# A change to a kernel

A Trainium2 kernel in raw Bass. Each change is traced through the code before it is run; then its result is given, and at the end why.

## The inputs

From the reference program:

~~~python
kernel_name = 'mk_conv_preact_d4_conv_nhwc768_r4_536b5c'
~~~

The reference program's inputs, by name, type and shape:

~~~text
x: float32 [1, 16, 16, 192]
L0_conv_qkv_w: float32 [192, 576]
L0_conv_qkv_b: float32 [576]
L0_conv_proj_w: float32 [192, 192]
L0_conv_proj_b: float32 [192]
L0_conv_rel_pos_h: float32 [31, 16]
L0_conv_rel_pos_w: float32 [31, 16]
L1_conv_wq: float32 [192, 192]
L1_conv_bq: float32 [192]
L1_conv_wk: float32 [192, 192]
L1_conv_bk: float32 [192]
L1_conv_wv: float32 [192, 192]
L1_conv_bv: float32 [192]
L1_conv_wo: float32 [192, 192]
L1_conv_bo: float32 [192]
L1_conv_attn_biases: float32 [12, 2]
L1_conv_ln1_g: float32 [192]
L1_conv_ln1_b: float32 [192]
L1_conv_ln3_g: float32 [192]
L1_conv_ln3_b: float32 [192]
L1_conv_w1: float32 [192, 768]
L1_conv_b1: float32 [768]
L1_conv_w2: float32 [768, 192]
L1_conv_b2: float32 [192]
L2_conv_registers: float32 [16, 192]
L2_conv_qkv_w: float32 [576, 192]
L2_conv_qkv_b: float32 [576]
L2_conv_out_w: float32 [192, 192]
L2_conv_out_b: float32 [192]
L3_conv_qkv_w: float32 [576, 192]
L3_conv_qkv_b: float32 [576]
L3_conv_proj_w: float32 [192, 192]
L3_conv_proj_b: float32 [192]
L3_conv_rel_pos_h: float32 [63, 16]
L3_conv_rel_pos_w: float32 [63, 16]
~~~

## The kernel

This version passes the check below. Parts that the changes do not touch are left out, as marked.

~~~python
from contextlib import ExitStack
import numpy as np
import concourse.bass as bass
from concourse import mybir
from concourse.alu_op_type import AluOpType as ALU
ACT = mybir.ActivationFunctionType
AX = mybir.AxisListType
F32 = mybir.dt.float32
F32R = mybir.dt.float32r
BF16 = mybir.dt.bfloat16
SIDE = 16
T = SIDE * SIDE
C = 192
CC = 96
NC = C // CC
HD = 16
NH = C // HD
HPC = CC // HD
P = 128
NG = 3
GH = 4
NPR = 6
DMA_WARM = (18, 3, 0, 8)
EARLY = 2
AFTER_MAXIMA = (8, 9)
MOVED_AFTER = {0: (2,), 3: (4, 6), 6: (8,), 7: (10,)}
NREG = 16
FF = 768
FM = FF // P
KEY0 = NREG
REG1 = KEY0 + T
KW = REG1 + 32
REACH = (SIDE // 2 + 3) * SIDE
WINDOW = NREG + REACH
GN_GROUP = C // 32
GN_EPS = 1e-5
LN_EPS = 1e-5
NREL = 2 * SIDE - 1
QK_SCALE = HD ** -0.5
MASKED = -2.0 ** 100
LAYERS = 4
REL_LAYERS = (0, 3)
TURNED = HD // 2 * HPC
KEYS_AT = 64
PACKED = KEYS_AT + TURNED
Q2 = NG * P
BLOCKS = 7
FREE = P - BLOCKS * HD
Q_HIGH, Q_LOW, Q_AGAIN, ROW_HIGH, COL_HIGH, ROW_LOW, COL_LOW = range(BLOCKS)
VEC = {name: 2 * n for n, name in enumerate(
    [f"bk{l}" for l in range(LAYERS)] + ["bkp"]
    + [f"{v}{l}" for l in range(LAYERS) for v in ("bq", "bo")] + ["bqp", "ln1g", "ln1b", "ln3g", "ln3b", "b2"])}
SCALED = ("w0", "w2", "w1", "wp", "w3")
def build(nc, a, out):
    with ExitStack() as ctx:
        def sb(name, shape, dt=F32):
            return ctx.enter_context(nc.sbuf_tensor(name, shape, dt))
        def key_column(l):
            return Q2 if l in REL_LAYERS else C
        def rows_of(stack, block, first=0, last=T):
            return stack[FREE + block:P:BLOCKS, :, first:last]
        def ps(name, shape):
            return ctx.enter_context(nc.psum_tensor(name, shape, F32))
        X = sb("X", [CC, NC, T])
        XN = sb("XN", [CC, NC, T])
        FL = sb("FL", [CC, NC, T])
        DV = sb("DV", [CC, NC, T])
        SQ = sb("SQ", [CC, NC, T])
        EPS = sb("EPS", [P, 1])
        ONES = sb("ONES", [1, P])
        VE = sb("VE", [CC, T])
        Y0 = sb("Y0", [CC, T])
        YN = sb("YN", [CC, T])
        QF = sb("QF", [CC, NC, T])
        KF = sb("KF", [CC, NC, T])
        QH = sb("QH", [CC, NC, T], F32R)
        QL = sb("QL", [CC, NC, T], F32R)
        KH = sb("KH", [CC, NC, T], F32R)
        KL = sb("KL", [CC, NC, T], F32R)
        QHL = sb("QHL", [P, NG, T], F32R)
        RF = {part: sb(f"RF{part}", [TURNED, NC, T]) for part in "qk"}
        RH = sb("RH", [P, NG, T], F32R)
        RL = sb("RL", [P, NG, T], F32R)
        QS = [sb(f"QS{i}", [P, NH, T], F32R) for i in range(2)]
        KS = sb("KS", [P, NH, KW], F32R)
        VX = sb("VX", [P, 2, NH, 32])
        VR = sb("VR", [P, NH, 32])
        PR = sb("PR", [P, NPR, 2 * T])
        PG = [sb(f"PG{i}", [P, T]) for i in range(2)]
        NM = [sb(f"NM{i}", [P, 2, P], F32R) for i in range(2)]
        TURNED_U = sb("TURNED_U", [P, T // 32, 32])
        TURNED_O = sb("TURNED_O", [P, T // 32, 32])
        RD = sb("RD", [P, T // 32, 1])
        O = [sb(f"O{i}", [P, T]) for i in range(NG)]
        SUMS = sb("SUMS", [CC, NC, 2])
        SQUARED = sb("SQUARED", [CC, NC, T])
        GM = sb("GM", [CC, NC, 2])
        GT = sb("GT", [CC, 6, NC])
        WQKV = [sb(f"WQKV{l}", [CC, NC, key_column(l) + 2 * C]) for l in range(LAYERS)]
        WP = sb("WP", [CC, NC, NC * PACKED])
        WO = [sb(f"WO{l}", [P, NG, C]) for l in range(LAYERS)]
        VB = sb("VB", [P, LAYERS, C])
# ... lines 103 to 105 left out
        VECS = sb("VECS", [PACKED, 2 * len(VEC)])
        QBIAS = sb("QBIAS", [P, len(REL_LAYERS), NG])
        RELT = sb("RELT", [P, 4, GH * 32])
        RELH = sb("RELH", [P, 4, GH * 32], F32R)
        RELL = sb("RELL", [P, 4, GH * 32], F32R)
        ROPE = sb("ROPE", [PACKED, 2, T])
        GAVG = sb("GAVG", [CC, CC])
        ONESC = sb("ONESC", [CC, CC])
        HOT = sb("HOT", [P, T])
        PCOL = sb("PCOL", [P, 3])
        ABT = sb("ABT", [P, 2, NH])
        ABH = sb("ABH", [P, 2, NH], F32R)
        ABL = sb("ABL", [P, 2, NH])
        ABS = sb("ABS", [P, 3, NH])
        REGT = sb("REGT", [CC, NC, P])
        KRF = sb("KRF", [CC, NC, NREG])
        KRH = sb("KRH", [CC, NC, NREG], F32R)
        KRL = sb("KRL", [CC, NC, NREG], F32R)
        VRB = sb("VRB", [P, C])
        WARM = sb("WARM", [P, 512], BF16)
        IDF = sb("IDF", [P, P])
        IDR = sb("IDR", [P, P], F32R)
        RINGS = [[ps(f"RING{r}{i}", [P, 512]) for i in range(2)] for r in range(2)]
        PA = ps("PA", [P, 512])
        PB = ps("PB", [P, 512])
        PC = [ps(f"PC{i}", [P, 512]) for i in range(2)]
        def hidden(m):
            return PR[:, m // 2, m % 2 * T:(m % 2 + 1) * T]
        RING_OF = {"q": 1, "w": 1, "vr": 1, "r": 1, "e": 1, "f": 1}
        MAXIMA = [PB, RINGS[0][1], RINGS[0][0]]
        def ring_order(l):
            found = [("q", l, 0), ("w", l, 0)] if l in REL_LAYERS else []
            found += [("vr", 0, 0)] if l == 0 else []
            for h in range(NH):
                if l == 2 and h in (EARLY, GH, NH - 2):
                    found.append(("r", l, h // GH))
                if h not in AFTER_MAXIMA:
                    found.append(("e", l, h))
            if l == 1:
                found += [("f", l, m) for m in range(FM // 2)]
            return found
        def readers(kind, l, i):
            return {"e": [("probs", i + 1)], "r": [("reg probs", i + 1)],
                    "f": [("hid", 2 * i + 2)], "q": [("ql", NG)], "w": [("rel l", 4)], "vr": [("vr", 1)]}[kind]
        uses = [[], []]
        for l in range(LAYERS):
            for use in ring_order(l):
                uses[RING_OF[use[0]]].append(use)
        number = {use: n for ring in uses for n, use in enumerate(ring)}
        def rel_bank(l, w, b):
            if w == 0:
                return PC[b]
            return slot("w", l, 0) if b else PA
        def rel_psum(l, w, b):
            terms = rel_bank(l, w, b)[0:64, 0:NG * P]
            if w == 0:
                return terms.rearrange("p (r g c) -> p g r c", r=SIDE // 2, g=NG)
            return terms.rearrange("p (c g r) -> p g r c", c=SIDE // 2, g=NG)
        def q_psum(l, g):
            return PA[:, g * T:(g + 1) * T] if g < 2 else slot("q", l, 0)[:, 0:T]
        def chunk_psum(part, l, i):
            bank = PA if part == "q" else PB
            if l not in REL_LAYERS:
                return (PC[part == "k"] if i else bank)[0:CC, 0:T]
            return bank[0:CC, i * T:(i + 1) * T]
        def swapped_rows(part):
            return slice(KEYS_AT, PACKED) if part == "k" else slice(0, TURNED)
        def swapped_psum(i):
            return (PC[0] if i else PA)[0:PACKED, T:2 * T]
        def rel_part(tile, w, b):
            if w == 0:
                return tile[0:64, :, :].rearrange("p g (b r c) -> p b g r c", b=2, r=SIDE // 2)[:, b]
            return tile[64:128, :, :].rearrange("p g (r b c) -> p b g r c", r=SIDE, b=2)[:, b]
        def reach(l, k):
            if l != 2:
                return slice(0, T)
            return slice(T - REACH, T) if k else slice(0, REACH)
        def half(tile, l, k):
            n = REACH if l == 2 else T
            return tile[:, k * n:(k + 1) * n]
        def exponents(l, h):
            return RINGS[0][h % 2] if h in AFTER_MAXIMA else slot("e", l, h)
        def slot(*use):
            return RINGS[RING_OF[use[0]]][number[use] % 2]
        loads = [("x", X, "xT"), ("gavg", GAVG, "gavg"), ("vecs", VECS, "vecs"), ("w0", WQKV[0], "w0"),
                 ("qbias", QBIAS, "qbias"), ("relt", RELT, "relt"), ("vb", VB, "vb"), ("w2", WQKV[2], "w2"), ("regt", REGT, "regt")]
        loads += [("pcol", PCOL, "pcol"), ("wo0", WO[0], "wo0"),
# ... lines 193 to 197 left out
        names = [f"{name} loaded" for name, _, _ in loads + later_loads]
        names += ["ident", "backgrounds", "warm", "keys zero", "act chain", "dve chain", "pool chain", "hot rows",
                  "zero rows", "kr psum", "kr f", "kr parts", "kr stack", "vr psum", "vr", "ab cols",
                  "ab rows", "mask rows", "k scaled", "rel hi", "rel lo", "idr", "rows clear", "stored", "hid psum", "hid", "ff psum"]
        signals = {name: {l: count for l in range(LAYERS)} for name, count in {
            "squares": NC, "gstats": 1, "ve": 1, "gm": 1, "y0": 1, "xn": 2,
            "v psum": 1, "k stack": 3 * 16, "max psum": NH, "max": NH, "v": 2, "early psum": 1, "early": 1, "mt psum": NG, "mt": NH // 2 - 1,
            "scores": NH, "probs": NH, "pv": NH, "o": NG, "y psum": 1}.items()}
        signals |= {name: {l: NC for l in range(LAYERS)} for name in ("kh", "kl")}
        signals |= {"q psum": {0: NG, 1: NC, 2: NC, 3: NG}, "k psum": {0: 1, 1: NC, 2: NC, 3: 1},
                    "turned": {1: 4 * NC}, "qf": {1: NC}, "kf": {1: NC},
                    "qh": {0: NG, 1: NC, 2: NC, 3: NG}, "ql": {0: NG, 1: NC, 2: NC, 3: NG},
                    "q stack": {l: (7 if l in REL_LAYERS else 3) * 16 for l in range(LAYERS)}, "later heads": {l: 6 * 16 for l in (1, 2)}}
        signals |= {"x": {l: 3 * NC if l == 1 else NC for l in range(LAYERS)}, "sums": {0: 1}}
        signals |= {name: {l: count for l in REL_LAYERS} for name, count in {
            "rel psum": 4, "rel h": 4, "rel l": 4, "second heads": 7 * 16, "third heads": 7 * 16}.items()}
        signals |= {name: {t: count for t in (1, 3)} for name, count in {
            "ln mean": 1, "dev": 2, "sq": 2, "ln var psum": 1, "ln ve": 1, "ln ln": 1, "ln y0": 1, "ln t": 2, "ni": 2}.items()}
        signals |= {name: {2: NG} for name in ("reg psum", "reg probs")}
        signals |= {name: {1: 0} for name in ("kr f", "vr", "hid")}
        names += [name for name in signals if name not in names]
        sems = {name: ctx.enter_context(nc.semaphore(name.replace(" ", "_"))) for name in names}
        def sem(name):
            return sems[name]
        def upto(name, l, count):
            return sems[name], sum(c for k, c in signals[name].items() if k < l) + count
        def loaded(eng, *what):
            for name in what:
                eng.wait_ge(sem(f"{name} loaded"), 16)
        def vec(name, i, rows=slice(0, CC)):
            return VECS[rows, VEC[name] + i:VEC[name] + i + 1]
        block = ctx.enter_context(nc.Block())
        @block.sync
        def _(sync):
            def load(wanted):
                for name, tile, src in wanted:
                    dst = tile[:, :, :] if len(tile.shape) == 3 else tile[:, :]
                    sync.dma_start(dst, a[src]).then_inc(sem(f"{name} loaded"), 16)
            load(loads)
            for l in range(LAYERS):
                def move(signal, stack, src, done, count=None):
                    sync.wait_ge(*upto(signal, l, count or signals[signal][l]))
                    sync.dma_start(stack.bitcast(F32), src.bitcast(F32)).then_inc(sem(done), 16)
                queries = QS[l % 2]
                if l == 1:
# ... lines 243 to 254 left out
                def move_group(signal, block, src, g, count):
                    move(signal, rows_of(queries, block)[:, g * GH:(g + 1) * GH], src[:, g, :],
                         ("q stack", "second heads", "third heads")[g], count)
                def high_queries(g):
                    for block in (Q_AGAIN, Q_HIGH):
                        move_group("qh", block, QHL[0:64], g, g + 1)
                def low_queries(g):
                    move_group("ql", Q_LOW, QHL[64:128], g, g + 1)
# ... lines 263 to 275 left out
                if l == 0:
                    sync.wait_ge(*upto("third heads", 0, 7 * 16))
                    load(later_loads)
            sync.wait_ge(*upto("x", 3, NC))
# ... lines 280 to 282 left out
        def _(pool):
# ... lines 284 to 294 left out
            for block in (ROW_HIGH, COL_HIGH, ROW_LOW, COL_LOW):
                pool.dma_start(rows_of(KS, block, KEY0, REG1),
                               a["hot"][FREE + block:P:BLOCKS, None, :].to_broadcast([HD, NH, T])).then_inc(sem("hot rows"), 16)
            pool.dma_start(KS[0:FREE, :, KEY0:REG1 + NREG], a["ones"]).then_inc(sem("zero rows"), 16)
            pool.dma_start(QS[0][0:FREE, :, :], a["zeros"]).then_inc(sem("zero rows"), 16)
            loaded(pool, "vecs")
            key_biases = VECS[:, 0:2 * (LAYERS + 1)]
            g.tensor_scalar(key_biases, key_biases, QK_SCALE, None, ALU.mult).then_inc(sem("k scaled"), 1)
            pool.wait_ge(sem("k scaled"), 1)
            def scale_keys(name, w, first=C):
                loaded(pool, name)
                g.tensor_scalar(w[:, :, first:first + C], w[:, :, first:first + C], QK_SCALE, None, ALU.mult)\
                    .then_inc(sem("k scaled"), 1)
                pool.wait_ge(sem("k scaled"), 2 + SCALED.index(name))
            scale_keys("w0", WQKV[0], Q2)
            for n, (tile, value) in enumerate((
                    (ONES[:, :], 1.0), (VX[:, :, :, :], 1.0), (NM[0][:, :, :].bitcast(F32), 0.0),
                    (NM[1][:, :, :].bitcast(F32), 0.0), (ONESC[:, :], 1.0 / C), (EPS[:, :], LN_EPS), (VR[:, :, :], 0.0))):
                g.memset(tile, value).then_inc(sem("backgrounds"), 1)
                pool.wait_ge(sem("backgrounds"), n + 1)
            scale_keys("w2", WQKV[2])
            for l in range(LAYERS):
                if l >= 2:
                    pool.wait_ge(*upto("scores", l - 2, NH))
                    g.memset(QS[l % 2][0:GH, :, :].bitcast(F32), 0.0).then_inc(sem("rows clear"), 1)
                if l == 0:
                    pool.wait_ge(sem("ab cols"), 1)
                    loaded(pool, "hot")
                    for h in range(NH):
                        g.tensor_scalar(QS[1][:, h, :], HOT[:, :], ABS[:, 2, h:h + 1], ABS[:, 1, h:h + 1], ALU.mult, ALU.add).then_inc(sem("ab rows"), 1)
                        pool.wait_ge(sem("ab rows"), h + 1)
                    scale_keys("w1", WQKV[1])
                    loaded(pool, "wp")
                    for m in range(NC):
                        keys = WP[:, :, m * PACKED + KEYS_AT:(m + 1) * PACKED]
                        ins = g.tensor_scalar(keys, keys, QK_SCALE, None, ALU.mult)
                        if m < NC - 1:
                            ins.then_inc(sem("pool chain"), 1)
# ... lines 333 to 336 left out
                if l == 1:
                    pool.wait_ge(sem("kr parts"), 2)
                    for col in (0, REG1):
                        for block, src in ((Q_HIGH, KRH), (Q_LOW, KRH), (Q_AGAIN, KRL)):
                            for i in range(NC):
                                pool.dma_start(rows_of(KS, block, col, col + NREG)[:, i * HPC:(i + 1) * HPC], src[:, i, :])\
                                    .then_inc(sem("kr stack"), 16)
                    pool.wait_ge(*upto("scores", 0, NH))
                    for block in (ROW_HIGH, COL_HIGH, ROW_LOW, COL_LOW):
                        pool.dma_start(rows_of(QS[0], block), a["mask"][FREE + block:P:BLOCKS, None, :].to_broadcast([HD, NH, T]))\
# ... lines 347 to 352 left out
        def _(act):
            n = [0]
            def link(ins):
                n[0] += 1
                ins.then_inc(sem("act chain"), 1)
                act.wait_ge(sem("act chain"), n[0])
            A = nc.scalar.activation
            def rel_parts():
                loaded(act, "relt")
                A(RELH[:, :, :], RELT[:, :, :], ACT.Copy).then_inc(sem("rel hi"), 1)
            def squares(l):
                if l == 0:
                    loaded(act, "x")
                for i in range(NC):
                    if l:
                        act.wait_ge(*upto("x", l - 1, signals["x"][l - 1] - NC + i + 1))
                    A(SQUARED[:, i, :], X[:, i, :], ACT.Square, accum_out=SUMS[:, i, 1:2]).then_inc(sem("squares"), 1)
            def rsqrt_gn(l):
                act.wait_ge(*upto("ve", l, 1))
                link(A(GT[:, 1, :], GT[:, 0, :], ACT.Ln))
                A(GT[:, 2, :], GT[:, 1, :], ACT.Exp, scale=-0.5).then_inc(sem("y0"), 1)
            def layer_norm(t):
                for i in range(NC):
                    act.wait_ge(*upto("dev", t, i + 1))
                    A(SQ[:, i, :], DV[:, i, :], ACT.Square).then_inc(sem("sq"), 1)
                act.wait_ge(*upto("ln var psum", t, 1))
                A(Y0[:, :], PB[0:CC, 0:T], ACT.Ln, bias=EPS[0:CC, :]).then_inc(sem("ln ln"), 1)
                act.wait_ge(*upto("ln ln", t, 1))
                A(Y0[:, :], Y0[:, :], ACT.Exp, scale=-0.5).then_inc(sem("ln y0"), 1)
                g, b = ("ln1g", "ln1b") if t == 1 else ("ln3g", "ln3b")
                for i in range(NC):
                    act.wait_ge(*upto("ln t", t, i + 1))
                    A(XN[:, i, :], SQ[:, i, :], ACT.Identity, bias=vec(b, i), scale=vec(g, i))\
                        .then_inc(sem("ni"), 1)
            def k_high(l, i):
                act.wait_ge(*upto("k psum", l, i + 1 if l == 2 else 1))
                A(KH[:, i, :], chunk_psum("k", l, i), ACT.Identity, bias=vec(f"bk{l}", i)).then_inc(sem("kh"), 1)
            def move_keys(l):
                act.wait_ge(*upto("kh", l, 1))
                for block in (Q_HIGH, Q_LOW):
                    act.dma_start(rows_of(KS, block, KEY0, REG1)[:, 0:HPC].bitcast(F32), KH[:, 0, :].bitcast(F32))\
                        .then_inc(sem("k stack"), 16)
            def queries_keys(l):
                if l == 1:
                    for i in range(NC):
                        act.wait_ge(*upto("qf", 1, i + 1))
                        A(QH[:, i, :], QF[:, i, :], ACT.Copy).then_inc(sem("qh"), 1)
                        act.wait_ge(*upto("kf", 1, i + 1))
                        A(KH[:, i, :], KF[:, i, :], ACT.Copy).then_inc(sem("kh"), 1)
                        if i == 0:
                            move_keys(l)
                if l == 2:
                    for i in range(NC):
# ... lines 406 to 409 left out
                        if i == 0:
                            move_keys(l)
                if l in REL_LAYERS:
                    if l == 0:
                        loaded(act, "qbias")
                    for g in range(NG):
                        act.wait_ge(*upto("q psum", l, max(g + 1, 2)))
                        A(QHL[:, g, :], q_psum(l, g), ACT.Identity, bias=QBIAS[:, REL_LAYERS.index(l), g:g + 1])\
                            .then_inc(sem("qh"), 1)
                if l in REL_LAYERS:
                    for i in range(NC):
                        k_high(l, i)
                    for w in range(2):
                        for b in range(2):
                            act.wait_ge(*upto("rel psum", l, 2 * w + b + 1))
                            A(rel_part(RH, w, b), rel_psum(l, w, b), ACT.Copy).then_inc(sem("rel h"), 1)
            def value_columns(l):
                act.wait_ge(*upto("v psum", l, 1))
                if l == 0:
                    act.wait_ge(sem("backgrounds"), 2)
                for c in range(2):
                    A(VX[:, c, :, 0:HD], RINGS[0][0][:, c * C:(c + 1) * C].rearrange("p (h d) -> p h d", h=NH),
                      ACT.Copy).then_inc(sem("v"), 1)
            def early_maxima(l):
                act.wait_ge(*upto("early psum", l, 1))
                A(QS[l % 2][0:GH, 0:2, :], PA[0:GH, None, 0:T].to_broadcast([GH, 2, T]), ACT.Copy).then_inc(sem("early"), 1)
            def maxima(l, first):
                act.wait_ge(*upto("mt psum", l, first // GH + 1))
                A(QS[l % 2][0:GH, first:first + 2, :], PA[0:GH, None, 0:T].to_broadcast([GH, 2, T]), ACT.Copy)\
                    .then_inc(sem("mt"), 1)
            def probs(l, h):
                act.wait_ge(*upto("scores", l, h + 1))
                if h >= NPR:
                    act.wait_ge(*upto("pv", l, h - NPR + 1))
                n = 2 * (REACH if l == 2 else T)
                A(PR[:, h % NPR, 0:n], exponents(l, h)[:, 0:n], ACT.Exp).then_inc(sem("probs"), 1)
            def reg_probs(l, g):
                act.wait_ge(*upto("reg psum", l, g + 1))
                if g >= 2:
                    act.wait_ge(*upto("pv", l, GH * (g - 1)))
                A(PG[g % 2][:, :], slot("r", l, g)[:, 0:T], ACT.Exp).then_inc(sem("reg probs"), 1)
            act.preload_act_table_set("natural_log_exp_and_others")
            for l in range(LAYERS):
# ... lines 453 to 460 left out
                value_columns(l)
                if l == 0:
                    act.wait_ge(sem("kr psum"), 1)
                    for i in range(NC):
                        A(KRF[:, i, :], RINGS[0][1][0:CC, i * NREG:(i + 1) * NREG], ACT.Identity,
                          bias=vec("bk2", i)).then_inc(sem("kr f"), 1)
                early_maxima(l)
                for h in range(NH):
                    if l == 2 and h in (EARLY, GH, NH - 2):
                        reg_probs(l, h // GH)
                    probs(l, h)
                    for first in MOVED_AFTER.get(h, ()):
                        maxima(l, first)
                if l == 1:
                    layer_norm(3)
                    act.preload_act_table_set("gelu_and_others")
                    loaded(act, "b1")
                    for m in range(FM):
                        act.wait_ge(sem("hid psum"), m // 2 + 1)
# ... lines 480 to 483 left out
        def _(dve):
            n = [0]
            def link(ins):
                n[0] += 1
                ins.then_inc(sem("dve chain"), 1)
                dve.wait_ge(sem("dve chain"), n[0])
            V = nc.vector
            def selectors():
                dve.wait_ge(sem("ident"), 1)
                V.tensor_copy(IDR[:, :], IDF[:, :]).then_inc(sem("idr"), 1)
            def rel_parts():
                dve.wait_ge(sem("rel hi"), 1)
                V.tensor_tensor(RELL[:, :, :], RELT[:, :, :], RELH[:, :, :].bitcast(F32), ALU.subtract)\
                    .then_inc(sem("rel lo"), 1)
            def bias_cols():
                loaded(dve, "abt", "pcol")
                r = slice(0, P)
                link(V.tensor_copy(ABH[r], ABT[r]))
                link(V.tensor_tensor(ABL[r], ABT[r], ABH[r].bitcast(F32), ALU.subtract))
                link(V.tensor_scalar(ABS[r, 0:2], ABH[r].bitcast(F32), PCOL[r, 0:1], None, ALU.mult))
                link(V.scalar_tensor_tensor(out=ABS[r, 0:2], in0=ABL[r], scalar=PCOL[r, 1:2], in1=ABS[r, 0:2],
                                            op0=ALU.mult, op1=ALU.add))
                V.tensor_tensor(ABS[r, 2], ABS[r, 0], ABS[r, 1], ALU.subtract).then_inc(sem("ab cols"), 1)
# ... lines 507 to 529 left out
            def layer_norm(t):
                dve.wait_ge(*upto("ln mean", t, 1))
                for i in range(NC):
                    V.tensor_tensor(DV[:, i, :], FL[:, i, :], PA[0:CC, 0:T], ALU.subtract)\
                        .then_inc(sem("dev"), 1)
                dve.wait_ge(*upto("ln ln", t, 1))
                V.tensor_scalar(VE[:, :], PB[0:CC, 0:T], LN_EPS, None, ALU.add).then_inc(sem("ln ve"), 1)
                dve.wait_ge(*upto("ln ve", t, 1))
                dve.wait_ge(*upto("ln y0", t, 1))
                link(V.tensor_tensor(YN[:, :], Y0[:, :], Y0[:, :], ALU.mult))
                link(V.scalar_tensor_tensor(out=YN[:, :], in0=YN[:, :], scalar=-0.5, in1=VE[:, :],
                                            op0=ALU.mult, op1=ALU.mult))
                link(V.scalar_tensor_tensor(out=YN[:, :], in0=YN[:, :], scalar=1.5, in1=Y0[:, :],
                                            op0=ALU.add, op1=ALU.mult))
                for i in range(NC):
                    V.tensor_tensor(SQ[:, i, :], DV[:, i, :], YN[:, :], ALU.mult).then_inc(sem("ln t"), 1)
            def hi_lo(src, hi, lo, src_ready, hi_signal, hi_ready, lo_signal):
                dve.wait_ge(*src_ready)
                V.tensor_copy(hi, src).then_inc(sem(hi_signal), 1)
                dve.wait_ge(*hi_ready)
                V.tensor_tensor(lo, src, hi.bitcast(F32), ALU.subtract).then_inc(sem(lo_signal), 1)
# ... lines 551 to 560 left out
            def rotated_low(part, i, src, hi, lo):
                dve.wait_ge(*upto(f"{part}h", 1, i + 1))
                V.tensor_tensor(lo[:, i, :], src[:, i, :], hi[:, i, :].bitcast(F32), ALU.subtract)\
                    .then_inc(sem(f"{part}l"), 1)
            def queries_keys(l):
                def low_part(lo, part, hi, bias, ready, done, i):
                    dve.wait_ge(*upto(ready, l, i + 1 if l == 2 else NC))
                    V.scalar_tensor_tensor(out=lo[:, i, :], in0=chunk_psum(part, l, i),
                                           scalar=vec(bias, i), in1=hi[:, i, :].bitcast(F32), op0=ALU.add,
                                           op1=ALU.subtract).then_inc(sem(done), 1)
# ... lines 571 to 579 left out
                else:
                    if l == 2:
                        for i in range(NC):
                            low_part(QL, "q", QH, "bq2", "qh", "ql", i)
                            low_part(KL, "k", KH, "bk2", "kh", "kl", i)
                    else:
                        for g in range(NG):
                            dve.wait_ge(*upto("qh", l, max(g + 1, 2)))
                            V.scalar_tensor_tensor(out=QHL[64:128, g, :], in0=q_psum(l, g)[64:128],
                                                   scalar=QBIAS[64:128, REL_LAYERS.index(l), g:g + 1],
                                                   in1=QHL[64:128, g, :].bitcast(F32), op0=ALU.add, op1=ALU.subtract)\
                                .then_inc(sem("ql"), 1)
                        for i in range(NC):
                            low_part(KL, "k", KH, f"bk{l}", "kh", "kl", i)
                if l in REL_LAYERS:
                    for w in range(2):
                        for b in range(2):
                            dve.wait_ge(*upto("rel h", l, 2 * w + b + 1))
                            V.tensor_tensor(rel_part(RL, w, b), rel_psum(l, w, b), rel_part(RH, w, b).bitcast(F32),
                                            ALU.subtract).then_inc(sem("rel l"), 1)
            def maximum(l, h):
                g = h // GH
                if h == GH:
                    dve.wait_ge(*upto("early psum", l, 1))
                if h == 2 * GH:
                    dve.wait_ge(*upto("mt psum", l, 1))
                dve.wait_ge(*upto("max psum", l, h + 1))
                n_keys = WINDOW if l == 2 else T
                V.tensor_reduce(NM[1 if h < EARLY else g % 2][:, :, h % GH],
                                MAXIMA[h % 3][:, 0:2 * n_keys].rearrange("p (q k) -> p q k", q=2),
                                AX.X, ALU.max, negate=True).then_inc(sem("max"), 1)
            def normalised(l, g):
                dve.wait_ge(*upto("pv", l, GH * (g + 1)))
                link(V.transpose(TURNED_U[:, :, :].rearrange("p b r -> p (b r)"), PC[g % 2][:, 0:T]))
                link(V.reciprocal(RD[:, :, :], TURNED_U[:, :, HD:HD + 1]))
                link(V.tensor_tensor(TURNED_O[:, :, :], TURNED_U[:, :, :], RD[:, :, :].to_broadcast([P, T // 32, 32]),
                                     ALU.mult))
                V.transpose(O[g][:, :], TURNED_O[:, :, :].rearrange("p b r -> p (b r)")).then_inc(sem("o"), 1)
            def registers():
# ... lines 619 to 626 left out
                for j in range(GH):
                    q = slice(32 * j, 32 * j + 32)
                    V.tensor_scalar(VR[q, j:NH:GH, 0:HD],
                                    VRB[q, :].rearrange("p (h d) -> p h d", h=NH)[:, j:NH:GH], PCOL[q, 2:3], None,
                                    ALU.mult).then_inc(sem("vr"), 1)
# ... lines 632 to 672 left out
        def _(pe):
            M = nc.tensor.matmul
            def keep_warm(bank, n):
                for _ in range(n):
                    M(bank, WARM[:, 0:P], WARM[:, :], start=True, stop=True)
            def take(*use):
                if number[use] >= 2:
                    former = uses[RING_OF[use[0]]][number[use] - 2]
                    for name, count in readers(*former):
                        pe.wait_ge(*upto(name, former[1], count))
                return slot(*use)
            def chunk_ready(ready, n_ready, k):
                pe.wait_ge(ready, n_ready - NC + k + 1)
            def project(dst, w, c0, ready, n_ready):
                for k in range(NC):
                    chunk_ready(ready, n_ready, k)
                    ins = M(dst, w[:, k, c0:c0 + CC], XN[:, k, :], start=(k == 0), stop=(k == NC - 1))
                return ins
# ... lines 691 to 706 left out
            def value_chunk(l, c):
                s = RINGS[0][0][:, c * C:(c + 1) * C]
                for k in range(NC):
                    M(s, XN[:, k, c * P:(c + 1) * P], WQKV[l][:, k, key_column(l) + C:key_column(l) + 2 * C], start=(k == 0),
                      stop=False)
                ins = M(s, ONES[:, :], VB[0:1, l, :], start=False, stop=True)
                if c:
                    ins.then_inc(sem("v psum"), 1)
            def for_maxima(l, h):
                if h >= 3:
                    pe.wait_ge(*upto("max", l, h - 2))
                elif h == 2:
                    pe.wait_ge(*upto("v", l, 2))
                elif h == 1 and l == 0:
                    pe.wait_ge(sem("kr f"), NC)
                s = MAXIMA[h % 3]
                if h == HPC and l not in REL_LAYERS:
                    pe.wait_ge(*upto("later heads", l, 6 * 16))
                if h in (GH, 2 * GH) and l in REL_LAYERS:
                    pe.wait_ge(*upto("second heads" if h == GH else "third heads", l, 7 * 16))
                for q in range(2):
                    if l == 2:
                        keys = slice(0, WINDOW) if q == 0 else slice(REG1 + NREG - WINDOW, REG1 + NREG)
                    else:
                        keys = slice(KEY0, REG1)
                    n_keys = keys.stop - keys.start
                    ins = M(s[:, q * n_keys:(q + 1) * n_keys], QS[l % 2][:, h, q * P:(q + 1) * P], KS[:, h, keys],
                            start=True, stop=True)
                ins.then_inc(sem("max psum"), 1)
            def turn_early(l):
                pe.wait_ge(*upto("max", l, EARLY))
                pe.wait_ge(sem("idr"), 1)
                for q in range(2):
                    ins = M(PA[:, q * P:(q + 1) * P], NM[1][:, q, :], IDR[:, :], start=True, stop=True)
                ins.then_inc(sem("early psum"), 1)
            def turn_maxima(l, g):
                pe.wait_ge(*upto("max", l, GH * (g + 1)))
                pe.wait_ge(*(upto("mt", l, 2 * g - 1) if g else upto("early", l, 1)))
                for q in range(2):
                    ins = M(PA[:, q * P:(q + 1) * P], NM[g % 2][:, q, :], IDR[:, :], start=True, stop=True)
                ins.then_inc(sem("mt psum"), 1)
            def reg_scores(l, g):
                s = take("r", l, g)
                pe.wait_ge(*upto("mt", l, 2 * g + 1))
                for j in range(GH):
                    dst = s[32 * j:32 * j + 32, 0:T]
                    ins = M(dst, KS[:, GH * g + j, REG1:KW].bitcast(F32), QS[l % 2][:, GH * g + j, :].bitcast(F32),
                            start=True, stop=True)
                ins.then_inc(sem("reg psum"), 1)
            def scores(l, h):
                if h in AFTER_MAXIMA:
                    pe.wait_ge(*upto("max", l, NH))
                    s = exponents(l, h)
                else:
                    s = take("e", l, h)
                if h < EARLY:
                    pe.wait_ge(*upto("early", l, 1))
                else:
                    pe.wait_ge(*upto("mt", l, h // 2))
                for k in range(2):
                    ins = M(half(s, l, k), KS[:, h, KEY0 + k * P:KEY0 + (k + 1) * P], QS[l % 2][:, h, reach(l, k)],
                            start=True, stop=True)
                ins.then_inc(sem("scores"), 1)
            def values(l, first):
                g = first // GH
                heads = range(first, first + 2)
                pe.wait_ge(*upto("probs", l, first + 2))
                if first == 0:
                    pe.wait_ge(*upto("v", l, 2))
                    if l == 2:
                        pe.wait_ge(sem("vr"), 1 + 2 * GH)
                if first % GH == 0 and g >= 2:
                    pe.wait_ge(*upto("o", l, g - 1))
                if first % GH == 0 and l == 2:
                    pe.wait_ge(*upto("reg probs", l, g + 1))
                def columns(h):
                    return PC[g % 2][32 * (h % GH):32 * (h % GH) + 32, 0:T]
                if l == 2:
                    for h in heads:
                        M(columns(h), VR[:, h, :], PG[g % 2][:, :], start=True, stop=False, skip_group_check=True)
                for k in range(2):
                    for h in heads:
                        ins = M(columns(h)[:, reach(l, k)], VX[:, k, h, :], half(PR[:, h % NPR, :], l, k),
                                start=(k == 0 and l != 2), stop=(k == 1), skip_group_check=(l == 2))
                        if k == 1:
                            ins.then_inc(sem("pv"), 1)
            def out_project(l, g):
                if g == 0:
                    loaded(pe, f"wo{l}")
                pe.wait_ge(*upto("o", l, g + 1))
                for m in range(NC):
                    ins = M(PB[0:CC, m * T:(m + 1) * T], WO[l][:, g, m * CC:(m + 1) * CC], O[g][:, :],
                            start=(g == 0 and m == 0), stop=(g == NG - 1), skip_group_check=True)
                if g == NG - 1:
                    ins.then_inc(sem("y psum"), 1)
# ... lines 802 to 815 left out
            def layer_norm(t, free, ready, n_ready):
                pe.wait_ge(ready, n_ready)
                for k in range(NC):
                    ins = M(PA[0:CC, 0:T], ONESC[:, :], FL[:, k, :], start=(k == 0), stop=(k == NC - 1))
                ins.then_inc(sem("ln mean"), 1)
                keep_warm(free, 4)
                for k in range(NC):
                    pe.wait_ge(*upto("sq", t, k + 1))
                    ins = M(PB[0:CC, 0:T], ONESC[:, :], SQ[:, k, :], start=(k == 0), stop=(k == NC - 1))
                ins.then_inc(sem("ln var psum"), 1)
                keep_warm(free, 16)
            pe.wait_ge(sem("warm"), 1)
            for l in range(LAYERS):
                free = RINGS[0][0][:, :]
                if l:
                    pe.wait_ge(*upto("probs", l - 1, max(AFTER_MAXIMA) + 1))
                keep_warm(free, 9 if l == 0 else 10)
                if l == 0:
# ... lines 834 to 890 left out
                if l == 2:
                    pe.wait_ge(sem("mask rows"), 4 * 16)
                    pe.wait_ge(sem("kr stack"), 12 * 16)
                pe.wait_ge(*upto("kl", l, NC if l in REL_LAYERS else 1))
                keep_warm(PB[:, :], DMA_WARM[l])
                pe.wait_ge(*upto("q stack", l, signals["q stack"][l]))
                pe.wait_ge(*upto("k stack", l, 48))
                spare = take("e", l, 1)[:, :]
                for h in range(3):
                    for_maxima(l, h)
                keep_warm(spare, 2)
                for_maxima(l, 3)
                keep_warm(spare, 1)
                turn_early(l)
                for_maxima(l, 4)
                keep_warm(spare, 2)
                scores(l, 0)
                for_maxima(l, 5)
                scores(l, 1)
                turn_maxima(l, 0)
                for_maxima(l, 6)
                for_maxima(l, 7)
                if l == 2:
                    reg_scores(l, 0)
                scores(l, 2)
                for_maxima(l, 8)
                scores(l, 3)
                for_maxima(l, 9)
                turn_maxima(l, 1)
                values(l, 0)
                for_maxima(l, 10)
                for_maxima(l, 11)
                if l == 2:
                    reg_scores(l, 1)
                scores(l, 4)
                scores(l, 5)
                values(l, 2)
                turn_maxima(l, 2)
                scores(l, 6)
                scores(l, 7)
                values(l, 4)
                scores(l, 8)
                scores(l, 9)
                values(l, 6)
                if l == 2:
                    reg_scores(l, 2)
                scores(l, 10)
                scores(l, 11)
                values(l, 8)
                values(l, 10)
                out_project(l, 0)
                out_project(l, 1)
                out_project(l, 2)
                if l == 1:
                    free = take("f", 1, 0)[:, :]
                    keep_warm(free, 4)
                    layer_norm(3, free, *upto("x", 1, NC))
                    loaded(pe, "ff1", "ff2")
# ... lines 949 to 957 left out
                    for c in range(FM):
                        pe.wait_ge(sem("hid"), c + 1)
                        for m in range(NC):
                            ins = M(PA[0:CC, m * T:(m + 1) * T], W2[:, c, m * CC:(m + 1) * CC], hidden(c),
                                    start=(c == 0 and m == 0), stop=(c == FM - 1), skip_group_check=True)
                    ins.then_inc(sem("ff psum"), 1)
def layouts(inp):
    f32 = np.float32
    heads = np.arange(NH)
# ... lines 967 to 971 left out
    def qk_order(l, w):
        by_head = (order_rel, order_turned, order, order_rel)[l]
        q = w[..., np.tile(order2, (1, 2)).reshape(Q2)] if l in REL_LAYERS else w[..., by_head]
        k = w[..., C + by_head]
        return np.concatenate([q, k, w[..., 2 * C:]], -1)
    def chunks(w):
        return np.ascontiguousarray(w.reshape(NC, CC, -1).transpose(1, 0, 2))
    def column(v):
        return v.reshape(NC, CC).T
    def by_quadrant(w):
        padded = np.zeros((NG, GH, 32, C), f32)
        padded[:, :, :HD] = w.reshape(NG, GH, HD, C)
        return np.ascontiguousarray(padded.transpose(1, 2, 0, 3).reshape(P, NG, C))
    def swapped(w):
        return w.reshape(*w.shape[:-1], NH, 2, HD // 2)[..., ::-1, :].reshape(w.shape)
    def toeplitz(rel):
        t = np.zeros((2, HD, GH, 32, GH), f32)
        for j in range(GH):
            t[:, :, j, :NREL, j] = rel[:NREL][::-1].T
        return t.reshape(P, GH * 32)
    L = {k: np.asarray(v) for k, v in inp.items()}
# ... lines 993 to 1000 left out
    def packed(q, k):
        both = np.zeros((*q.shape[:-1], NC, PACKED), f32)
        for w, first in ((q, 0), (k, KEYS_AT)):
            turned = swapped(w)[..., order_turned].reshape(*w.shape[:-1], NC, CC)[..., :TURNED]
            both[..., first:first + TURNED] = turned
        return both
# ... lines 1007 to 1024 left out
    first = np.clip(np.arange(SIDE) - 3, 0, SIDE - 7)
# ... lines 1026 to 1035 left out
    for first in (0, KEYS_AT):
# ... lines 1037 to 1060 left out
def kernel(**inputs):
    import concourse.bacc as bacc
    from concourse.bass_utils import run_bass_kernel_spmd
    nc = bacc.Bacc("TRN2", target_bir_lowering=False, num_devices=1)
    arrays = layouts(inputs)
    args = {name: nc.dram_tensor(f"in_{name}", v.shape, F32, kind="ExternalInput").ap() for name, v in arrays.items()}
    out = nc.dram_tensor("out_xT", (CC, NC, T), F32, kind="ExternalOutput").ap()
    build(nc, args, out)
    r = run_bass_kernel_spmd(nc, [{f"in_{name}": v for name, v in arrays.items()}], core_ids=[0])
    got = r.results[0]["out_xT"]
    return got.transpose(2, 1, 0).reshape(1, SIDE, SIDE, C)
~~~

## The check

Each version is built for the chip and then run in the instruction-level simulator with its race detector on. The run must end, and the outputs must be finite and agree with the reference within bounds. A version can fail by a data race, a semaphore race, a deadlock, NaN or inf, wrong values, a read of memory that it has not written, or a refusal by the build. The simulator fills memory that was never written with NaN and refuses most reads of bytes that still belong to an earlier tile.

## Change 1, to the kernel above

~~~diff
--- before.py
+++ after.py
@@ -21,9 +21,13 @@
 GH = 4
 NPR = 6
 DMA_WARM = (18, 3, 0, 8)
-EARLY = 2
+TURNS = ((0,), (1,), (2, 3), (4, 5), (6, 7), (8, 9, 10, 11))
+COPIES = ((0,), (1,), (2, 3), (4, 5), (6, 7), (8, 9), (10, 11))
+TURN_OF = {h: t for t, heads in enumerate(TURNS) for h in heads}
+COPY_OF = {h: c for c, heads in enumerate(COPIES) for h in heads}
+REG_SLOTS = (2, 6, 10)
 AFTER_MAXIMA = (8, 9)
-MOVED_AFTER = {0: (2,), 3: (4, 6), 6: (8,), 7: (10,)}
+COPIED_AFTER = {1: 2, 2: 3, 4: 4, 6: 5, 7: 6}
 NREG = 16
 FF = 768
 FM = FF // P
@@ -87,7 +91,7 @@
         VR = sb("VR", [P, NH, 32])
         PR = sb("PR", [P, NPR, 2 * T])
         PG = [sb(f"PG{i}", [P, T]) for i in range(2)]
-        NM = [sb(f"NM{i}", [P, 2, P], F32R) for i in range(2)]
+        NM = sb("NM", [P, len(TURNS), 2, P], F32R)
         TURNED_U = sb("TURNED_U", [P, T // 32, 32])
         TURNED_O = sb("TURNED_O", [P, T // 32, 32])
         RD = sb("RD", [P, T // 32, 1])
@@ -137,7 +141,7 @@
             found = [("q", l, 0), ("w", l, 0)] if l in REL_LAYERS else []
             found += [("vr", 0, 0)] if l == 0 else []
             for h in range(NH):
-                if l == 2 and h in (EARLY, GH, NH - 2):
+                if l == 2 and h in REG_SLOTS:
                     found.append(("r", l, h // GH))
                 if h not in AFTER_MAXIMA:
                     found.append(("e", l, h))
@@ -183,6 +187,8 @@
         def half(tile, l, k):
             n = REACH if l == 2 else T
             return tile[:, k * n:(k + 1) * n]
+        def turn_bank(t):
+            return PC[1] if t in (1, 3) else PA
         def exponents(l, h):
             return RINGS[0][h % 2] if h in AFTER_MAXIMA else slot("e", l, h)
         def slot(*use):
@@ -201,7 +207,7 @@
                   "ab rows", "mask rows", "k scaled", "rel hi", "rel lo", "idr", "rows clear", "stored", "hid psum", "hid", "ff psum"]
         signals = {name: {l: count for l in range(LAYERS)} for name, count in {
             "squares": NC, "gstats": 1, "ve": 1, "gm": 1, "y0": 1, "xn": 2,
-            "v psum": 1, "k stack": 3 * 16, "max psum": NH, "max": NH, "v": 2, "early psum": 1, "early": 1, "mt psum": NG, "mt": NH // 2 - 1,
+            "v psum": 1, "k stack": 3 * 16, "max psum": NH, "max": NH, "v": 2, "mt psum": len(TURNS), "mt": len(COPIES),
             "scores": NH, "probs": NH, "pv": NH, "o": NG, "y psum": 1}.items()}
         signals |= {name: {l: NC for l in range(LAYERS)} for name in ("kh", "kl")}
         signals |= {"q psum": {0: NG, 1: NC, 2: NC, 3: NG}, "k psum": {0: 1, 1: NC, 2: NC, 3: 1},
@@ -308,8 +314,8 @@
                 pool.wait_ge(sem("k scaled"), 2 + SCALED.index(name))
             scale_keys("w0", WQKV[0], Q2)
             for n, (tile, value) in enumerate((
-                    (ONES[:, :], 1.0), (VX[:, :, :, :], 1.0), (NM[0][:, :, :].bitcast(F32), 0.0),
-                    (NM[1][:, :, :].bitcast(F32), 0.0), (ONESC[:, :], 1.0 / C), (EPS[:, :], LN_EPS), (VR[:, :, :], 0.0))):
+                    (ONES[:, :], 1.0), (VX[:, :, :, :], 1.0), (NM[:, 0:3].bitcast(F32), 0.0),
+                    (NM[:, 3:6].bitcast(F32), 0.0), (ONESC[:, :], 1.0 / C), (EPS[:, :], LN_EPS), (VR[:, :, :], 0.0))):
                 g.memset(tile, value).then_inc(sem("backgrounds"), 1)
                 pool.wait_ge(sem("backgrounds"), n + 1)
             scale_keys("w2", WQKV[2])
@@ -430,13 +436,12 @@
                 for c in range(2):
                     A(VX[:, c, :, 0:HD], RINGS[0][0][:, c * C:(c + 1) * C].rearrange("p (h d) -> p h d", h=NH),
                       ACT.Copy).then_inc(sem("v"), 1)
-            def early_maxima(l):
-                act.wait_ge(*upto("early psum", l, 1))
-                A(QS[l % 2][0:GH, 0:2, :], PA[0:GH, None, 0:T].to_broadcast([GH, 2, T]), ACT.Copy).then_inc(sem("early"), 1)
-            def maxima(l, first):
-                act.wait_ge(*upto("mt psum", l, first // GH + 1))
-                A(QS[l % 2][0:GH, first:first + 2, :], PA[0:GH, None, 0:T].to_broadcast([GH, 2, T]), ACT.Copy)\
-                    .then_inc(sem("mt"), 1)
+            def maxima(l, c):
+                heads = COPIES[c]
+                t = TURN_OF[heads[0]]
+                act.wait_ge(*upto("mt psum", l, t + 1))
+                A(QS[l % 2][0:GH, heads[0]:heads[-1] + 1, :], turn_bank(t)[0:GH, None, 0:T].to_broadcast([GH, len(heads), T]),
+                  ACT.Copy).then_inc(sem("mt"), 1)
             def probs(l, h):
                 act.wait_ge(*upto("scores", l, h + 1))
                 if h >= NPR:
@@ -464,13 +469,14 @@
                     for i in range(NC):
                         A(KRF[:, i, :], RINGS[0][1][0:CC, i * NREG:(i + 1) * NREG], ACT.Identity,
                           bias=vec("bk2", i)).then_inc(sem("kr f"), 1)
-                early_maxima(l)
+                for c in range(2):
+                    maxima(l, c)
                 for h in range(NH):
-                    if l == 2 and h in (EARLY, GH, NH - 2):
+                    if l == 2 and h in REG_SLOTS:
                         reg_probs(l, h // GH)
                     probs(l, h)
-                    for first in MOVED_AFTER.get(h, ()):
-                        maxima(l, first)
+                    if h in COPIED_AFTER:
+                        maxima(l, COPIED_AFTER[h])
                 if l == 1:
                     layer_norm(3)
                     act.preload_act_table_set("gelu_and_others")
@@ -598,14 +604,9 @@
                             V.tensor_tensor(rel_part(RL, w, b), rel_psum(l, w, b), rel_part(RH, w, b).bitcast(F32),
                                             ALU.subtract).then_inc(sem("rel l"), 1)
             def maximum(l, h):
-                g = h // GH
-                if h == GH:
-                    dve.wait_ge(*upto("early psum", l, 1))
-                if h == 2 * GH:
-                    dve.wait_ge(*upto("mt psum", l, 1))
                 dve.wait_ge(*upto("max psum", l, h + 1))
                 n_keys = WINDOW if l == 2 else T
-                V.tensor_reduce(NM[1 if h < EARLY else g % 2][:, :, h % GH],
+                V.tensor_reduce(NM[:, TURN_OF[h], :, h % GH],
                                 MAXIMA[h % 3][:, 0:2 * n_keys].rearrange("p (q k) -> p q k", q=2),
                                 AX.X, ALU.max, negate=True).then_inc(sem("max"), 1)
             def normalised(l, g):
@@ -733,21 +734,21 @@
                     ins = M(s[:, q * n_keys:(q + 1) * n_keys], QS[l % 2][:, h, q * P:(q + 1) * P], KS[:, h, keys],
                             start=True, stop=True)
                 ins.then_inc(sem("max psum"), 1)
-            def turn_early(l):
-                pe.wait_ge(*upto("max", l, EARLY))
-                pe.wait_ge(sem("idr"), 1)
+            def turn_maxima(l, t):
+                pe.wait_ge(*upto("max", l, TURNS[t][-1] + 1))
+                if t == 0:
+                    pe.wait_ge(sem("idr"), 1)
+                if t == 1 and l not in REL_LAYERS:
+                    pe.wait_ge(*upto("kl", l, NC))
+                if t >= 2:
+                    former = TURNS[t - 1 if t == len(TURNS) - 1 else t - 2]
+                    pe.wait_ge(*upto("mt", l, COPY_OF[former[-1]] + 1))
                 for q in range(2):
-                    ins = M(PA[:, q * P:(q + 1) * P], NM[1][:, q, :], IDR[:, :], start=True, stop=True)
-                ins.then_inc(sem("early psum"), 1)
-            def turn_maxima(l, g):
-                pe.wait_ge(*upto("max", l, GH * (g + 1)))
-                pe.wait_ge(*(upto("mt", l, 2 * g - 1) if g else upto("early", l, 1)))
-                for q in range(2):
-                    ins = M(PA[:, q * P:(q + 1) * P], NM[g % 2][:, q, :], IDR[:, :], start=True, stop=True)
+                    ins = M(turn_bank(t)[:, q * P:(q + 1) * P], NM[:, t, q, :], IDR[:, :], start=True, stop=True)
                 ins.then_inc(sem("mt psum"), 1)
             def reg_scores(l, g):
                 s = take("r", l, g)
-                pe.wait_ge(*upto("mt", l, 2 * g + 1))
+                pe.wait_ge(*upto("mt", l, COPY_OF[GH * g + GH - 1] + 1))
                 for j in range(GH):
                     dst = s[32 * j:32 * j + 32, 0:T]
                     ins = M(dst, KS[:, GH * g + j, REG1:KW].bitcast(F32), QS[l % 2][:, GH * g + j, :].bitcast(F32),
@@ -759,15 +760,12 @@
                     s = exponents(l, h)
                 else:
                     s = take("e", l, h)
-                if h < EARLY:
-                    pe.wait_ge(*upto("early", l, 1))
-                else:
-                    pe.wait_ge(*upto("mt", l, h // 2))
+                pe.wait_ge(*upto("mt", l, COPY_OF[h] + 1))
                 for k in range(2):
                     ins = M(half(s, l, k), KS[:, h, KEY0 + k * P:KEY0 + (k + 1) * P], QS[l % 2][:, h, reach(l, k)],
                             start=True, stop=True)
                 ins.then_inc(sem("scores"), 1)
-            def values(l, first):
+            def values(l, first, k):
                 g = first // GH
                 heads = range(first, first + 2)
                 pe.wait_ge(*upto("probs", l, first + 2))
@@ -781,15 +779,14 @@
                     pe.wait_ge(*upto("reg probs", l, g + 1))
                 def columns(h):
                     return PC[g % 2][32 * (h % GH):32 * (h % GH) + 32, 0:T]
-                if l == 2:
+                if l == 2 and k == 0:
                     for h in heads:
                         M(columns(h), VR[:, h, :], PG[g % 2][:, :], start=True, stop=False, skip_group_check=True)
-                for k in range(2):
-                    for h in heads:
-                        ins = M(columns(h)[:, reach(l, k)], VX[:, k, h, :], half(PR[:, h % NPR, :], l, k),
-                                start=(k == 0 and l != 2), stop=(k == 1), skip_group_check=(l == 2))
-                        if k == 1:
-                            ins.then_inc(sem("pv"), 1)
+                for h in heads:
+                    ins = M(columns(h)[:, reach(l, k)], VX[:, k, h, :], half(PR[:, h % NPR, :], l, k),
+                            start=(k == 0 and l != 2), stop=(k == 1), skip_group_check=(l == 2))
+                    if k == 1:
+                        ins.then_inc(sem("pv"), 1)
             def out_project(l, g):
                 if g == 0:
                     loaded(pe, f"wo{l}")
@@ -900,44 +897,49 @@
                     for_maxima(l, h)
                 keep_warm(spare, 2)
                 for_maxima(l, 3)
-                keep_warm(spare, 1)
-                turn_early(l)
+                turn_maxima(l, 0)
                 for_maxima(l, 4)
-                keep_warm(spare, 2)
+                turn_maxima(l, 1)
                 scores(l, 0)
                 for_maxima(l, 5)
                 scores(l, 1)
-                turn_maxima(l, 0)
                 for_maxima(l, 6)
+                turn_maxima(l, 2)
                 for_maxima(l, 7)
+                values(l, 0, 0)
                 if l == 2:
                     reg_scores(l, 0)
                 scores(l, 2)
                 for_maxima(l, 8)
+                turn_maxima(l, 3)
                 scores(l, 3)
                 for_maxima(l, 9)
-                turn_maxima(l, 1)
-                values(l, 0)
+                values(l, 0, 1)
                 for_maxima(l, 10)
+                scores(l, 4)
+                turn_maxima(l, 4)
                 for_maxima(l, 11)
+                scores(l, 5)
+                values(l, 2, 0)
+                values(l, 2, 1)
                 if l == 2:
                     reg_scores(l, 1)
-                scores(l, 4)
-                scores(l, 5)
-                values(l, 2)
-                turn_maxima(l, 2)
                 scores(l, 6)
+                turn_maxima(l, 5)
                 scores(l, 7)
-                values(l, 4)
+                values(l, 4, 0)
+                values(l, 4, 1)
                 scores(l, 8)
                 scores(l, 9)
-                values(l, 6)
+                values(l, 6, 0)
+                values(l, 6, 1)
                 if l == 2:
                     reg_scores(l, 2)
                 scores(l, 10)
                 scores(l, 11)
-                values(l, 8)
-                values(l, 10)
+                for first in (8, 10):
+                    values(l, first, 0)
+                    values(l, first, 1)
                 out_project(l, 0)
                 out_project(l, 1)
                 out_project(l, 2)
~~~

### Trace

1. The diff in order.
- Constants: `EARLY` becomes `TURNS` (6 turns), `COPIES` (7 copies), `TURN_OF`, `COPY_OF`, `REG_SLOTS = (2, 6, 10)`; `MOVED_AFTER` becomes `COPIED_AFTER = {1: 2, 2: 3, 4: 4, 6: 5, 7: 6}`.
- `NM`: two [P, 2, P] tiles become one [P, 6, 2, P] tile, 2048 to 6144 bytes per partition.
- `ring_order`: places "r" at `REG_SLOTS`.
- `turn_bank`: PC[1] for turns 1 and 3, PA for the others.
- Signals: "early psum" and "early" go; "mt psum" counts 6, "mt" counts 7.
- Pool: the two NM memsets cover turns 0-2 and 3-5.
- ACT: `maxima(l, c)`; copies 0 and 1 precede the head loop.
- DVE: `maximum` loses two waits and writes `NM[:, TURN_OF[h], :, h % GH]`.
- PE: `turn_maxima(l, t)`, `reg_scores` and `scores` wait on "mt" through `COPY_OF`; `values` takes k; the call order is rearranged.

2. Space and operands. NM grows by 4 KiB. The printed tiles are far from the limit (the largest are QS at 24576 bytes, KS at 14592 and WQKV at 21504 in all), and three declaration lines are left out. The turn matmul takes `NM[:, t, q, :]`, a [128, 128] slice with unit step, and writes 256 fp32 columns of one bank in two halves. The copy reads PSUM on ACT, which the engine may do. Nothing here is refused.

3. NM contents. Does a turn read an unwritten column? Turn 0 writes column 0, turn 1 column 1, turn 2 columns 2 and 3, turn 3 columns 0 and 1, turn 4 columns 2 and 3, turn 5 all four. The rest come from the two memsets, whose slices 0:3 and 3:6 cover all six turns. The DVE wait on "backgrounds", if any, lies in left-out lines. Rows of other heads were already carried in the old NM tiles, so selection rests on `KS[0:FREE]` from `a["ones"]`, whose construction is left out.

4. The removed DVE waits. They kept `maximum` from overwriting an NM tile still being turned. Now each turn owns a slice. The rewrite in the next layer follows `max psum` of that layer, incremented by a PE matmul after all earlier turns; the Trainium skill's TensorE page states that matmuls start and complete in program order. That closes the reuse.

5. Bank reuse between turns. PA serves t = 0, 2, 4, 5; PC[1] serves t = 1, 3. Turn 2 waits for mt 1 (copy 0), turn 3 for mt 2 (copy 1), turn 4 for mt 3 (copy 2), turn 5 for `COPY_OF[7] + 1` = 5 (copy 4). Each is the reader of the previous turn in the same bank. Copies 5 and 6 both read turn 5, and the next layer's PE work lies behind scores(10), which waits for mt 7. Closed.

6. PC[1] against its other users. In layers 1 and 2 k chunk 1 is there, and `if t == 1 and l not in REL_LAYERS` waits for kl = NC; in layer 2 kl follows kh on the same chunk, while layer 1 passes through left-out rotation lines. In layers 0 and 3 `rel_bank(l, 0, 1)` is PC[1]; "q stack" at 7 * 16 precedes the first maximum, and the moves of the row and column blocks that would tie it to "rel l" are in left-out lines. Then values(4, 0) writes PC[1] after scores(4), which waits for mt 4, the copy of turn 3. No conflict is shown by printed lines.

7. Order of waits in layers 0 and 1, by hand. Turn 0 needs max 1, turn 1 max 2. scores(0) needs mt 1, scores(1) mt 2; ACT gives both before its loop. Turn 2 needs max 4, after for_maxima(6). values(0, 0) needs probs 2, and scores(0) and (1) are issued. scores(2) needs mt 3, given after probs(1). scores(4) needs mt 4, given after probs(2). scores(6) needs mt 5, given after probs(4). Turn 5 needs max 12 and mt 5. scores(8) needs mt 6, after probs(6), which needs pv 1 from values(0, 1). scores(10) needs mt 7, after probs(7). All causes precede their waits on PE, so these layers proceed.

8. Layer 2: which extra waits does `values` carry? For first = 0, besides probs and "v": `if l == 2: pe.wait_ge(sem("vr"), 1 + 2 * GH)`, and the unchanged lines `if first % GH == 0 and l == 2: pe.wait_ge(*upto("reg probs", l, g + 1))`. This is not conditioned on k, so values(2, 0, 0) waits for reg probs 1: the sum over earlier layers is zero, because the signal exists only as `{2: NG}`. The wait is needed, since the k == 0 branch multiplies `PG[g % 2]`.

9. Who raises reg probs to 1? Only `reg_probs(2, 0)` on ACT, called at h = 2, and it first does `act.wait_ge(*upto("reg psum", l, g + 1))`, value 1. Only `reg_scores` increments "reg psum". The new PE order is `for_maxima(l, 7)`, `values(l, 0, 0)`, then `if l == 2: reg_scores(l, 0)`. PE therefore waits at values(2, 0, 0) for an ACT result that needs a matmul standing later in PE's own stream.

10. Could something else release it? Before the change, reg_scores(l, 0) came ahead of scores(2), and values(l, 0) came only after turn_maxima(l, 1). A semaphore wait on PE blocks that stream; the reorder window described by the Trainium skill's TensorE page moves only LDWEIGHTS ahead, never a later MATMUL past a wait. ACT does probs(0), probs(1), copy 2 and then stops at reg psum 1. PE's wait on reg probs stays at 0. The cycle is closed on every schedule.

11. The remaining groups in layer 2. values(4, 0) wants reg probs 2, and reg_scores(l, 1) stands before scores(6), earlier on PE; values(8, 0) wants 3, with reg_scores(l, 2) before scores(10). reg_scores(0) itself would want mt 3, which copy 2 supplies. Only group 0 is out of order.

12. Weighing. The new PC[1] sharing rests in part on left-out lines but has its visible waits, so a race there is only possible. The layer 2 cycle PE (reg probs 1) → ACT (reg psum 1) → PE (reg_scores after values) is certain. The forecast is that layers 0 and 1 run and the kernel then stops in layer 2 at values(2, 0, 0): a deadlock.

Verdict before the run: it deadlocks (chance of passing: 2 in 100).

### Result

The version deadlocked.

~~~text
DeadlockException: Deadlock detected!
simulate(): machine quiescent with 41 timeline(s) still parked — deadlock:
  core 0 I-166: parked on SemWait { wait: SyncWait { sync_type: semaphore, id: 175, ant_name: Some("qh"), wait_mode: sem_ge_imm, wait_value: Some(8), wait_reg: None }, receive_overhead_ns: 0 }
  core 0 I-1805: parked on SemWait { wait: SyncWait { sync_type: semaphore, id: 196, ant_name: Some("reg_probs"), wait_mode: sem_ge_imm, wait_value: Some(1), wait_reg: None }, receive_overhead_ns: 29 }
  core 0 I-2260: parked on SemWait { wait: SyncWait { sync_type: semaphore, id: 96, ant_name: Some("barrier_Pool_Activation_PE_DVE_SP_gather"), wait_mode: sem_ge_imm, wait_value: Some(4), wait_reg: None }, receive_overhead_ns: 8 }
  core 0 I-542: parked on SemWait { wait: SyncWait { sync_type: semaphore, id: 195, ant_name: Some("reg_psum"), wait_mode: sem_ge_imm, wait_value: Some(1), wait_reg: None }, receive_overhead_ns: 8 }
[cut]
~~~

## Trying a fix

Step 9 found this fault: `reg_probs` at least 1 is PE's wait in `values(2, 0, 0)`, and `reg_psum` at least 1 is ACT's in `reg_probs(2, 0)`. A repair can put `reg_scores(l, 0)` before that call. Swapping the two keeps the split and early `values`.

~~~diff
--- before.py
+++ after.py
@@ -907,7 +907,7 @@
                 turn_maxima(l, 2)
                 for_maxima(l, 7)
-                values(l, 0, 0)
                 if l == 2:
                     reg_scores(l, 0)
+                values(l, 0, 0)
                 scores(l, 2)
                 for_maxima(l, 8)
~~~

`reg_scores(2, 0)` needs mt 3, which copy 2 gives after `probs(2, 1)`, and ring slot r, whose former reader is probs 1. Both precede `reg_probs(2, 0)` on ACT, so the cycle opens. The ring order e0, e1, r0, e2 is unchanged, and groups 1 and 2 already stand in order. No count or space changes. What remains is the sharing of PC[1] in layers 2 and 3, which the deadlock hid and which rests partly on left-out lines. Chance of passing: 90 in 100.

The patched version passed the check.

The pass confirms that the swap opens the cycle and that the PC[1] sharing, which the deadlock hid in layers 2 and 3, holds in the simulator; the patched version was not run on a chip. The patch cures the fault and adds no wait. It gives up only the place of `values(l, 0, 0)` ahead of `reg_scores(l, 0)` in layer 2; the split and the early call before `scores(l, 2)` stay. No other printed group needs mending.

## Why change 1 failed

A wait on PE may only name a result whose causes do not stand later in PE's own stream. That follows from the in-order stream. Here the result of `reg_probs` on ACT has `reg_scores` on PE as its cause. Before the change `reg_scores(l, 0)` came ahead of `scores(l, 2)`, and `values(l, 0)` came only after `turn_maxima(l, 1)`.

A chip would hang too (not run): the code's waits form the cycle, and the Trainium skill's page on debugging hangs names unsatisfiable semaphore waits as a cause.

The trace in hindsight. The forecast before the run was right. Steps 8 to 10 decided it: the "reg probs" wait in `values`, which does not depend on k, its only producer, and that producer's dependence on a matmul later in PE's stream.

Step 11's finding that only group 0 is out of order is borne out: the patched version moves nothing in groups 1 and 2, and it passed. It also settles, for the simulator, the PC[1] sharing doubt in step 6, since it leaves `turn_bank` as it was. Steps 3 and 6 rested partly on left-out lines (the DVE wait on "backgrounds", the contents of `a["ones"]`, the rotation and the moves that tie to "rel l").

To carry over. When a matmul group is split and its first part moved earlier on PE, list every wait that the moved part carries in each layer, and check that no awaited result comes, through another engine, from an instruction that now stands later in PE's own stream.
